# Mamba block, then two windowed-attention layers, over sixteen sequences

A Trainium2 kernel in raw Bass, and a series of changes to it. Each change is traced through the code, then its result is given.

`load` brings the weights into SBUF, `mamba(s, 0, None)` handles the first sequence alone, and each of the 15 trips of `nc.Fori(0, B - 1)` runs `layers` for sequence `i` merged with `mamba` for sequence `i + 1`; a last `layers` finishes sequence 15. Each stage is a list of `Op`s, and `run_block` turns it into one program per engine, where each op first waits on the semaphores of the ops in its `after` list. Four PSUM banks belong to `mamba` and four to `layers`, and `Bank.readers` names the ops that the next matmul into a bank waits for. Every `run_block` ends with a barrier, a `sem_clear` of `round_sems` on the sync engine and a second barrier, so counts restart at zero each round. The result goes through `o_buf` to `out` by one sync-engine store per call of `layers`, and the sync engine waits for that store before its part of the block ends.

## The inputs

The reference program's inputs, by name, type and shape:

~~~text
L0_attn_x: float32 [16, 512, 128]
L0_attn_in_proj_w: float32 [128, 512]
L0_attn_conv_w: float32 [256, 4]
L0_attn_conv_b: float32 [256]
L0_attn_x_proj_w: float32 [256, 40]
L0_attn_dt_proj_w: float32 [8, 256]
L0_attn_dt_proj_b: float32 [256]
L0_attn_A_log: float32 [256, 16]
L0_attn_D_param: float32 [256]
L0_attn_out_proj_w: float32 [256, 128]
L0_ffn_wqkv: float32 [2, 128, 1536]
L0_ffn_q_scale: float32 [2, 64]
L0_ffn_k_scale: float32 [2, 64]
L0_ffn_wo: float32 [2, 512, 128]
L0_ffn_ln_g: float32 [2, 128]
L0_ffn_ln_b: float32 [2, 128]
L0_ffn_w1: float32 [2, 128, 682]
L0_ffn_b1: float32 [2, 682]
L0_ffn_w2: float32 [2, 341, 128]
L0_ffn_b2: float32 [2, 128]
~~~

## The kernel

This version passes the check below.

~~~python
from contextlib import ExitStack
import numpy as np
import concourse.bass as bass
from concourse import mybir
F32 = mybir.dt.float32
BF16 = mybir.dt.bfloat16
I32 = mybir.dt.int32
ALU = mybir.AluOpType
ACT = mybir.ActivationFunctionType
AX = mybir.AxisListType.X
B, T, D = 16, 512, 128
P = 128
NT = T // P
DI, NH2 = 256, 2
NS, NCONV, RANK = 16, 4, 8
DEPTH, HEADS, DH, WIN = 2, 8, 64, 64
INNER = HEADS * DH
NC = INNER // P
HID = 341
HCH = [(0, 128), (128, 128), (256, HID - 256)]
EPS = 1e-5
NEG = -1.0e30
MAGIC = 0x5F3759DF
class Op:
    def __init__(self, engine, run, after, cost, sem, step):
        self.engine, self.run, self.cost, self.sem, self.step = engine, run, cost, sem, step
        self.after = [a for a in after if a is not None]
        self.value = None
        for a in self.after:
            a.waited = True
        self.waited = step == 16
class Stage:
    def __init__(self, sems):
        self.sems, self.ops = sems, []
    def add(self, engine, run, *after, cost=None, dma=None):
        cost = cost if cost is not None else {"pe": 0.3, "sp": 0.0}.get(engine, 0.6)
        self.ops.append(Op(engine, run, after, cost, dma or self.sems[engine], 16 if dma else 1))
        return self.ops[-1]
    def pe(self, run, *after, **k):
        return self.add("pe", run, *after, **k)
    def act(self, run, *after, **k):
        return self.add("act", run, *after, **k)
    def dve(self, run, *after, **k):
        return self.add("dve", run, *after, **k)
    def pool(self, run, *after, **k):
        return self.add("pool", run, *after, **k)
    def sp(self, run, dma, *after, **k):
        return self.add("sp", run, *after, dma=dma, **k)
class Bank:
    def __init__(self, tile):
        self.t, self.readers = tile, []
def merged(stages, lead):
    keyed = []
    for n, s in enumerate(stages):
        total = sum(o.cost for o in s.ops)
        at = 0.0
        for k, o in enumerate(s.ops):
            keyed.append((lead[n] + (1 - lead[n]) * at / total, n, k, o))
            at += o.cost
    return [o for *_, o in sorted(keyed, key=lambda x: x[:3])]
def run_block(nc, ops, sems):
    count = {}
    for o in ops:
        if o.waited:
            count[o.sem.num] = count.get(o.sem.num, 0) + o.step
            o.value = count[o.sem.num]
    def program(name):
        def body(e):
            seen = {}
            for o in ops:
                if o.engine != name:
                    continue
                for a in o.after:
                    if seen.get(a.sem.num, 0) < a.value:
                        seen[a.sem.num] = a.value
                        e.wait_ge(a.sem, a.value)
                last = o.run(e)
                if o.waited:
                    last.then_inc(o.sem, o.step)
        return body
    with nc.Block() as block:
        block.sync(program("sp"))
        block.gpsimd(program("pool"))
        block.scalar(program("act"))
        block.vector(program("dve"))
        block.tensor(program("pe"))
    nc.all_engine_barrier()
    nums = sorted(s.num for s in sems)
    assert nums == list(range(nums[0], nums[0] + len(nums)))
    nc.sync.sem_clear(range(nums[0], nums[-1] + 1))
    nc.all_engine_barrier()
def bcast(ap, shape):
    return ap.to_broadcast(shape)
def build(nc, a, out):
    with ExitStack() as ctx:
        def sb(name, shape, dt=F32):
            return ctx.enter_context(nc.sbuf_tensor(name, shape, dt))
        def sem(name):
            return ctx.enter_context(nc.semaphore(name))
        engines = ("pe", "act", "dve", "pool", "sp")
        m_sems = {e: sem(f"mamba_{e}") for e in engines}
        l_sems = {e: sem(f"layers_{e}") for e in engines}
        s_x = sem("x_loaded")
        s_w = sem("weights_loaded")
        s_out = sem("out_stored")
        s_vs = [sem(f"v_shifted_{n}") for n in range(DEPTH * 2)]
        round_sems = [*m_sems.values(), *l_sems.values(), s_x, s_w, s_out, *s_vs]
        mb = [Bank(ctx.enter_context(nc.psum_tensor(f"m_bank{n}", [P, T], F32))) for n in range(4)]
        lb = [Bank(ctx.enter_context(nc.psum_tensor(f"l_bank{n}", [P, T], F32))) for n in range(4)]
        ident = sb("ident", [P, P])
        identb = sb("identb", [P, P], BF16)
        shift = sb("shift", [P, 2, P])
        selb = sb("selb", [96, 2 * NS, P], BF16)
        maskb = sb("maskb", [P, NT * P], BF16)
        half = sb("half", [P, NT])
        w_in = sb("w_in", [P, 2 * DI])
        conv_w = sb("conv_w", [P, NH2, NCONV])
        conv_b = sb("conv_b", [P, NH2])
        w_x = sb("w_x", [P, NH2, RANK + 2 * NS])
        w_dt = sb("w_dt", [2 * NS + RANK, DI])
        dt_b = sb("dt_b", [P, NH2])
        a_neg = sb("a_neg", [P, NH2, NS])
        d_par = sb("d_par", [P, NH2])
        w_out = sb("w_out", [P, NH2, D])
        wqkv = sb("wqkv", [P, DEPTH, 3 * INNER])
        wo = sb("wo", [P, DEPTH, NC, D])
        ln_g = sb("ln_g", [P, DEPTH])
        ln_b = sb("ln_b", [P, DEPTH])
        w1 = sb("w1", [P, DEPTH, 2 * HID])
        b1 = sb("b1", [P, DEPTH, 6])
        w2 = sb("w2", [P, DEPTH, 3, D])
        tab = sb("tab", [P, DEPTH, 4, NT, DH])
        scl = sb("scl", [P, DEPTH, 4, DH])
        a_log = sb("a_log", [P, NH2, NS])
        x_in = sb("x_in", [P, NT, D])
        m_stat = sb("m_stat", [P, NT, 6])
        m_mv = sb("m_mv", [P, NT, 2])
        m_ve = sb("m_ve", [P, NT])
        m_rs = sb("m_rs", [P, NT])
        m_xn = sb("m_xn", [P, NT, D])
        xn_t = sb("xn_t", [P, T])
        x_pad = sb("x_pad", [P, NH2, NCONV - 1 + T])
        cv = sb("cv", [P, NH2, T])
        u = sb("u", [P, NH2, T])
        zs = sb("zs", [P, NH2, T])
        bc3 = sb("bc3", [96, T], BF16)
        bc_r1 = sb("bc_r1", [32, T])
        bc_mid = sb("bc_mid", [32, T], BF16)
        dt_r = sb("dt_r", [2 * NS + RANK, T])
        dt_abs = cv
        dt = sb("dt", [P, NH2, T])
        du = sb("du", [P, NH2, T])
        da = sb("da", [P, 2, NH2, T])
        dbu = sb("dbu", [P, NH2, T])
        hs = sb("hs", [P, 2, NH2, T])
        cs = sb("cs", [P, 2, T])
        gy = sb("gy", [P, 2, NH2, T])
        yg = cv
        x_next = sb("x_next", [P, NT, D])
        x_cur = sb("x_cur", [P, NT, D])
        xa = sb("xa", [P, NT, D])
        l_stat = sb("l_stat", [P, NT, 6])
        l_mv = sb("l_mv", [P, NT, 2])
        l_ve = sb("l_ve", [P, NT])
        l_rs = sb("l_rs", [P, NT])
        h_t = sb("h_t", [P, T])
        sq = sb("sq", [P, 2, INNER])
        ss = sb("ss", [P, NT, 2, HEADS])
        rn = sb("rn", [P, NT, 2, HEADS])
        rn_t = sb("rn_t", [P, NT, 2, HEADS])
        rq8 = sb("rq8", [P, NT, HEADS])
        m1 = sb("m1", [P, 2, INNER])
        m2 = sb("m2", [P, 2, INNER])
        qr = sb("qr", [P, NT, INNER])
        kr = sb("kr", [P, NT, INNER])
        v = sb("v", [P, NT, HEADS, DH + 1])
        vs = sb("vs", [P, NT, HEADS, DH + 1])
        q_t = sb("q_t", [P, NC, T])
        rot = q_t[:, 0:2, :].rearrange("p c (a t d) -> p (c a) t d", a=2, t=NT)
        k_t = sb("k_t", [P, NC, WIN + T])
        mx = sb("mx", [P, HEADS, NT])
        nb = sb("nb", [P, HEADS, NT])
        pr = m1[:, :, :].rearrange("p b (t k) -> p b t k", t=NT)
        p_t = m2
        rd = sb("rd", [P, HEADS, NT])
        o = qr
        o_t = q_t
        h2 = sb("h2", [P, NT, D])
        h2n = sb("h2n", [P, NT, D])
        h2_t = sb("h2_t", [P, T])
        ge = sb("ge", [P, 2, T])
        ff = sb("ff", [P, 3, T])
        o_buf = sb("o_buf", [P, NT, D])
        def load(s):
            loads = [
                (ident[:, :], a["c_ident"]),
                (shift[:, :, :], a["c_shift"].rearrange("a p n -> p a n")),
                (gy[0:96, 0, :, :].rearrange("p a b -> p (a b)"), a["c_sel"][:, 0:1024]),
                (gy[0:96, 1, :, :].rearrange("p a b -> p (a b)"), a["c_sel"][:, 1024:2048]),
                (hs[0:96, 0, :, :].rearrange("p a b -> p (a b)"), a["c_sel"][:, 2048:3072]),
                (hs[0:96, 1, :, :].rearrange("p a b -> p (a b)"), a["c_sel"][:, 3072:4096]),
                (cs[:, 0, :], a["c_mask"]),
                (w_in[:, :], a["L0_attn_in_proj_w"]),
                (w_x[:, :, 0:2 * NS], a["L0_attn_x_proj_w"][:, RANK:].rearrange("(h p) n -> p h n", p=P)),
                (w_x[:, :, 2 * NS:], a["L0_attn_x_proj_w"][:, 0:RANK].rearrange("(h p) n -> p h n", p=P)),
                (w_dt[2 * NS:, :], a["L0_attn_dt_proj_w"]),
                (w_out[:, :, :], a["L0_attn_out_proj_w"].rearrange("(h p) n -> p h n", p=P)),
                (conv_w[:, :, :], a["L0_attn_conv_w"].rearrange("(h p) k -> p h k", p=P)),
                (a_log[:, :, :], a["L0_attn_A_log"].rearrange("(h p) k -> p h k", p=P)),
                (wqkv[:, :, :], a["L0_ffn_wqkv"].rearrange("l p n -> p l n")),
                (w1[:, :, :], a["L0_ffn_w1"].rearrange("l p n -> p l n")),
                *((rot[:, q, :, :], a["c_rot"][q, :, :].rearrange("(t p) d -> p t d", p=P)) for q in range(4)),
            ]
            for dst, name in ((conv_b, "L0_attn_conv_b"), (dt_b, "L0_attn_dt_proj_b"), (d_par, "L0_attn_D_param")):
                loads.append((dst[:, :], a[name].rearrange("(h p) -> p h", p=P)))
            for dst, name in ((ln_g, "L0_ffn_ln_g"), (ln_b, "L0_ffn_ln_b")):
                loads.append((dst[:, :], a[name].rearrange("l p -> p l")))
            for l in range(DEPTH):
                loads.append((wo[:, l, :, :], a["L0_ffn_wo"][l, :, :].rearrange("(c p) n -> p c n", p=P)))
                for c, (c0, n) in enumerate(HCH):
                    loads.append((w2[0:n, l, c, :], a["L0_ffn_w2"][l, c0:c0 + n, :]))
                    for g in range(2):
                        src = a["L0_ffn_b1"][l:l + 1, g * HID + c0:g * HID + c0 + n]
                        loads.append((b1[0:n, l, 3 * g + c:3 * g + c + 1], src.rearrange("a p -> p a")))
                loads.append((w2[n:n + 1, l, 2, :], a["L0_ffn_b2"][l:l + 1, :]))
                for q, name in ((0, "L0_ffn_q_scale"), (2, "L0_ffn_k_scale")):
                    src = a[name][l:l + 1, :]
                    hd = DH // 2
                    for dst, piece in ((scl[:, l, q, :], src), (scl[:, l, q + 1, 0:hd], src[:, hd:DH]),
                                       (scl[:, l, q + 1, hd:DH], src[:, 0:hd])):
                        loads.append((dst, piece.to_broadcast([P, piece.shape[1]])))
            for n, (dst, src) in enumerate(loads):
                w = s.sp(lambda e, d=dst, r=src: e.dma_start(d, r, allow_slow_non_contiguous=True), s_w)
            s.dve(lambda e: e.memset(half[:, :], -0.5))
            s.dve(lambda e: e.memset(x_pad[:, :, 0:NCONV - 1], 0.0))
            s.dve(lambda e: e.memset(h_t[DH:, 0:1], 0.0))
            s.dve(lambda e: e.memset(k_t[:, :, 0:WIN], 0.0))
            s.dve(lambda e: e.memset(v[:, :, :, :], 1.0))
            s.dve(lambda e: e.memset(vs[0:WIN, 0, :, :], 0.0))
            s.dve(lambda e: e.memset(ff[:, 2, :], 1.0))
            s.dve(lambda e: e.tensor_copy(identb[:, :], ident[:, :]), w)
            s.dve(lambda e: e.tensor_copy(selb[:, 0:8, :].rearrange("p a b -> p (a b)"), gy[0:96, 0, :, :].rearrange("p a b -> p (a b)")), w)
            s.dve(lambda e: e.tensor_copy(selb[:, 8:16, :].rearrange("p a b -> p (a b)"), gy[0:96, 1, :, :].rearrange("p a b -> p (a b)")), w)
            s.dve(lambda e: e.tensor_copy(selb[:, 16:24, :].rearrange("p a b -> p (a b)"), hs[0:96, 0, :, :].rearrange("p a b -> p (a b)")), w)
            s.dve(lambda e: e.tensor_copy(selb[:, 24:32, :].rearrange("p a b -> p (a b)"), hs[0:96, 1, :, :].rearrange("p a b -> p (a b)")), w)
            s.dve(lambda e: e.tensor_copy(maskb[:, :], cs[:, 0, :]), w)
            for l in range(DEPTH):
                for q in range(4):
                    s.dve(lambda e, l=l, q=q: e.tensor_tensor(
                        tab[:, l, q, :, :], rot[:, q, :, :], bcast(scl[:, l, q:q + 1, :], [P, NT, DH]), ALU.mult), w)
            ex = s.act(lambda e: e.activation(a_neg[:, :, :], a_log[:, :, :], ACT.Exp), w)
            s.dve(lambda e: e.tensor_scalar(a_neg[:, :, :], a_neg[:, :, :], -1.0, None, ALU.mult), ex)
        def norm_scale(s, src, st, mv, ve, rs, *after):
            n = None
            for t in range(NT):
                n = s.dve(lambda e, t=t: e.bn_stats(st[:, t, :], src(t)), *after, cost=0.2)
            for t in range(NT):
                n2 = s.dve(lambda e, t=t: e.bn_aggr(mv[:, t, :], st[:, t, :]), n, cost=0.1)
            n3 = s.dve(lambda e: e.tensor_scalar(ve[:, :], mv[:, :, 1], EPS, None, ALU.add), n2, cost=0.1)
            return s.pool(lambda e: e.tensor_tensor(rs[:, :], ve[:, :], half[:, :], ALU.pow), n3, cost=1)
        def normalise(s, dst, src, mv, rs, *after):
            for t in range(NT):
                n = s.dve(lambda e, t=t: e.tensor_scalar(dst(t), src(t), mv[:, t, 0:1], rs[:, t:t + 1],
                                                         ALU.subtract, ALU.mult), *after, cost=0.2)
            return n
        def transposes(s, bank, src, *after):
            for n in range(4):
                last = s.pe(lambda e, n=n: e.transpose(bank.t[:, n * P:(n + 1) * P], src(n), ident[:, :]),
                            *after, *bank.readers, cost=0.11)
            return last
        def mamba(s, b, x_next_free):
            B0, B1, B2, B3 = mb
            for k in mb:
                k.readers = []
            ld = s.sp(lambda e: e.dma_start(x_in[:, :, :], a["L0_attn_x"][bass.ds(b, 1), :, :].rearrange(
                "b (t p) d -> p (b t) d", p=P)), s_x)
            rs = norm_scale(s, lambda t: x_in[:, t, :], m_stat, m_mv, m_ve, m_rs, ld)
            xn = normalise(s, lambda t: m_xn[:, t, :], lambda t: x_in[:, t, :], m_mv, m_rs, rs)
            tr = transposes(s, B0, lambda n: m_xn[:, n, :], xn)
            xt = s.act(lambda e: e.activation(xn_t[:, :], B0.t[:, :], ACT.Copy), tr)
            B0.readers = [xt]
            proj = []
            for c, bank in enumerate((B1, B2, B3, B0)):
                proj.append(s.pe(lambda e, c=c, bank=bank: e.matmul(
                    bank.t[:, :], w_in[:, c * P:(c + 1) * P], xn_t[:, :], start=True, stop=True),
                    xt, *bank.readers, cost=0.85))
            cv_done = []
            for h, bank in enumerate((B1, B2)):
                cp = s.act(lambda e, h=h, bank=bank: e.activation(
                    x_pad[:, h, NCONV - 1:], bank.t[:, :], ACT.Copy), proj[h])
                bank.readers = [cp]
                n = s.dve(lambda e, h=h: e.tensor_scalar(
                    cv[:, h, :], x_pad[:, h, NCONV - 1:], conv_w[:, h, NCONV - 1:NCONV], conv_b[:, h:h + 1],
                    ALU.mult, ALU.add), cp)
                for k in range(NCONV - 1):
                    n = s.dve(lambda e, h=h, k=k: e.scalar_tensor_tensor(
                        cv[:, h, :], x_pad[:, h, k:k + T], conv_w[:, h, k:k + 1], cv[:, h, :],
                        ALU.mult, ALU.add), n)
                cv_done.append(n)
            for h, bank in enumerate((B3, B0)):
                bank.readers = [s.act(lambda e, h=h, bank=bank: e.activation(zs[:, h, :], bank.t[:, :], ACT.Silu),
                                      proj[2 + h])]
            for h in range(NH2):
                us = s.act(lambda e, h=h: e.activation(u[:, h, :], cv[:, h, :], ACT.Silu), cv_done[h])
            for h in range(NH2):
                xp = s.pe(lambda e, h=h: e.matmul(B1.t[0:2 * NS + RANK, :], w_x[:, h, :], u[:, h, :],
                                                  start=h == 0, stop=h == 1), us, *B1.readers, cost=0.85)
            hi = s.act(lambda e: e.activation(bc3[0:32, :], B1.t[0:32, :], ACT.Copy), xp)
            dr = s.act(lambda e: e.activation(dt_r[32:40, :], B1.t[32:40, :], ACT.Copy), xp)
            r1 = s.dve(lambda e: e.tensor_tensor(bc_r1[:, :], B1.t[0:32, :], bc3[0:32, :], ALU.subtract),
                       hi, dr)
            B1.readers = [r1]
            mid = s.dve(lambda e: e.tensor_copy(bc_mid[:, :], bc_r1[:, :]), r1)
            mid3 = s.act(lambda e: e.activation(bc3[32:64, :], bc_r1[:, :], ACT.Copy), r1)
            lo = s.dve(lambda e: e.tensor_tensor(bc3[64:96, :], bc_r1[:, :], bc_mid[:, :], ALU.subtract), mid)
            dts = []
            for h, bank in enumerate((B2, B3)):
                dp = s.pe(lambda e, h=h, bank=bank: e.matmul(
                    bank.t[:, :], w_dt[32:40, h * P:(h + 1) * P], dt_r[32:40, :], start=True, stop=True),
                    dr, *bank.readers, cost=0.85)
                ab = s.act(lambda e, h=h, bank=bank: e.activation(
                    dt_abs[:, h, :], bank.t[:, :], ACT.Abs, bias=dt_b[:, h:h + 1]), dp)
                rl = s.dve(lambda e, h=h, bank=bank: e.tensor_scalar(
                    dt[:, h, :], bank.t[:, :], dt_b[:, h:h + 1], 0.0, ALU.add, ALU.max), ab)
                bank.readers = [rl]
                dts.append((ab, rl))
            exs = [s.act(lambda e, h=h: e.activation(dt_abs[:, h, :], dt_abs[:, h, :], ACT.Exp, scale=-1.0), dts[h][0])
                   for h in range(NH2)]
            lns = [s.act(lambda e, h=h: e.activation(dt_abs[:, h, :], dt_abs[:, h, :], ACT.Ln, bias=1.0), exs[h])
                   for h in range(NH2)]
            for h in range(NH2):
                dd = s.dve(lambda e, h=h: e.tensor_tensor(dt[:, h, :], dt[:, h, :], dt_abs[:, h, :], ALU.add),
                           lns[h], dts[h][1])
                dudone = s.dve(lambda e, h=h: e.tensor_tensor(du[:, h, :], dt[:, h, :], u[:, h, :], ALU.mult), dd)
            acc = (B0, B1)
            das, scans, gs, ys = {}, {}, {}, {}
            def sum_state(n):
                for h in range(NH2):
                    ys[n, h] = s.pe(lambda e, h=h: e.matmul(
                        acc[h].t[:, :], ident[:, :], gy[:, n % 2, h, :], start=n == 0, stop=n == NS - 1),
                        gs[n, h], *(acc[h].readers if n == 0 else []), cost=0.85)
            cscp = {}
            for n in range(NS):
                j = n % 2
                bb = s.pe(lambda e, n=n: e.matmul(B2.t[:, :], selb[:, n, :], bc3[:, :], start=True, stop=True),
                          hi, mid3, lo, *B2.readers, cost=0.22)
                cc = s.pe(lambda e, n=n: e.matmul(B3.t[:, :], selb[:, NS + n, :], bc3[:, :], start=True, stop=True),
                          *B3.readers, cost=0.22)
                for h in range(NH2):
                    das[n, h] = s.act(lambda e, n=n, h=h, j=j: e.activation(
                        da[:, j, h, :], dt[:, h, :], ACT.Exp, scale=a_neg[:, h, n:n + 1]),
                        dd, scans.get((n - 2, h)))
                cscp[n] = s.act(lambda e, j=j: e.activation(cs[:, j, :], B3.t[:, :], ACT.Copy),
                                cc, gs.get((n - 2, 1)))
                B3.readers = [cscp[n]]
                for h in range(NH2):
                    db = s.dve(lambda e, h=h: e.tensor_tensor(dbu[:, h, :], du[:, h, :], B2.t[:, :], ALU.mult),
                               bb, dudone)
                    scans[n, h] = s.dve(lambda e, h=h, j=j: e.tensor_tensor_scan(
                        hs[:, j, h, :], da[:, j, h, :], dbu[:, h, :], 0.0, ALU.mult, ALU.add),
                        db, das[n, h], gs.get((n - 2, h)))
                B2.readers = [db]
                for h in range(NH2):
                    gs[n, h] = s.pool(lambda e, h=h, j=j: e.tensor_tensor(
                        gy[:, j, h, :], hs[:, j, h, :], cs[:, j, :], ALU.mult),
                        scans[n, h], cscp[n], ys.get((n - 2, h)), cost=1.2)
                if n:
                    sum_state(n - 1)
            sum_state(NS - 1)
            for h in range(NH2):
                yd = s.dve(lambda e, h=h: e.scalar_tensor_tensor(
                    yg[:, h, :], u[:, h, :], d_par[:, h:h + 1], acc[h].t[:, :], ALU.mult, ALU.add), ys[NS - 1, h])
                acc[h].readers = [yd]
                yz = s.dve(lambda e, h=h: e.tensor_tensor(yg[:, h, :], yg[:, h, :], zs[:, h, :], ALU.mult), yd)
            for t in range(NT):
                for h in range(NH2):
                    op = s.pe(lambda e, t=t, h=h: e.matmul(
                        B2.t[:, t * P:(t + 1) * P], yg[:, h, t * P:(t + 1) * P], w_out[:, h, :],
                        start=h == 0, stop=h == 1), yz, *B2.readers, cost=0.21)
            rs = norm_scale(s, lambda t: B2.t[:, t * P:(t + 1) * P], m_stat, m_mv, m_ve, m_rs, op)
            xn = normalise(s, lambda t: m_xn[:, t, :], lambda t: B2.t[:, t * P:(t + 1) * P], m_mv, m_rs, rs)
            s.dve(lambda e: e.tensor_tensor(x_next[:, :, :], m_xn[:, :, :], x_in[:, :, :], ALU.add),
                  xn, x_next_free)
        def layers(s, b):
            for k in lb:
                k.readers = []
            L0, L1, L2, L3 = lb
            first = s.dve(lambda e: e.tensor_copy(x_cur[:, :, :], x_next[:, :, :]))
            rs = norm_scale(s, lambda t: x_cur[:, t, :], l_stat, l_mv, l_ve, l_rs, first)
            x_done = normalise(s, lambda t: xa[:, t, :], lambda t: x_cur[:, t, :], l_mv, l_rs, rs)
            for l in range(DEPTH):
                x_done = layer(s, l, x_done)
            rs = norm_scale(s, lambda t: xa[:, t, :], l_stat, l_mv, l_ve, l_rs, x_done)
            xn = normalise(s, lambda t: xa[:, t, :], lambda t: xa[:, t, :], l_mv, l_rs, rs)
            wr = s.dve(lambda e: e.tensor_tensor(o_buf[:, :, :], xa[:, :, :], x_cur[:, :, :], ALU.add), xn)
            store = s.sp(lambda e: e.dma_start(out[bass.ds(b, 1), :, :].rearrange(
                "b (t p) d -> p (b t) d", p=P), o_buf[:, :, :]), s_out, wr)
            s.add("sp", lambda e: None, store)
            return first
        def layer(s, l, x_done):
            L0, L1, L2, L3 = lb
            tr = transposes(s, L0, lambda n: xa[:, n, :], x_done)
            c0 = s.act(lambda e: e.activation(h_t[0:DH, :], L0.t[0:DH, :], ACT.Copy), tr)
            c1 = s.act(lambda e: e.activation(h_t[DH:, 1:T], L0.t[DH:, 0:T - 1], ACT.Copy), tr)
            L0.readers = [c1]
            ring, at = [L1, L2, L3, L0], 0
            sq_read = {}
            m_read = {}
            added = {0: [], 1: []}
            for t in range(NT):
                for part in range(3):
                    bank = ring[at % 4]
                    at += 1
                    mm = s.pe(lambda e, t=t, part=part, bank=bank: e.matmul(
                        bank.t[:, :], h_t[:, t * P:(t + 1) * P], wqkv[:, l, part * INNER:(part + 1) * INNER],
                        start=True, stop=True), c0, c1, *bank.readers, cost=0.85)
                    if part == 2:
                        vc = s.act(lambda e, t=t, bank=bank: e.activation(
                            v[:, t, :, 0:DH], bank.t[:, :].rearrange("p (h d) -> p h d", h=HEADS), ACT.Copy), mm)
                        bank.readers = [vc]
                        continue
                    sqd = s.act(lambda e, part=part, bank=bank: e.activation(sq[:, part, :], bank.t[:, :], ACT.Square),
                                mm, sq_read.get(part))
                    sq_read[part] = red = s.dve(lambda e, t=t, part=part: e.tensor_reduce(
                        ss[:, t, part, :], sq[:, part, :].rearrange("p (h d) -> p h d", h=HEADS), AX, ALU.add), sqd)
                    q4 = bank.t[:, :].rearrange("p (h a d) -> p h a d", h=HEADS, a=2)
                    def table(n, t=t):
                        return bcast(tab[:, l, n, t:t + 1, :], [P, HEADS, DH]).rearrange("p h (a d) -> p h a d", a=2)
                    ma = s.dve(lambda e, q4=q4, part=part, tb=table(2 * part): e.tensor_tensor(
                        m1[:, part, :].rearrange("p (h a d) -> p h a d", h=HEADS, a=2), q4, tb, ALU.mult),
                        sqd, m_read.get(part))
                    mc = s.dve(lambda e, q4=q4, part=part, tb=table(2 * part + 1): e.tensor_tensor(
                        m2[:, part, :].rearrange("p (h a d) -> p h a d", h=HEADS, a=2), q4[:, :, ::-1, :], tb,
                        ALU.mult), sqd)
                    bank.readers = [mc]
                    dst = (qr, kr)[part]
                    m_read[part] = ad = s.pool(lambda e, t=t, part=part, dst=dst: e.tensor_tensor(
                        dst[:, t, :], m1[:, part, :], m2[:, part, :], ALU.add), mc, cost=1.2)
                    added[part].append(ad)
            v1 = s.sp(lambda e: e.dma_start(vs[0:WIN, 1:NT, :, :], v[WIN:, 0:NT - 1, :, :]), s_vs[2 * l], vc)
            v2 = s.sp(lambda e: e.dma_start(vs[WIN:, :, :, :], v[0:WIN, :, :, :]), s_vs[2 * l + 1], vc)
            flat = lambda x: x[:, :, :, :].rearrange("p t a h -> p (t a h)")
            n = s.dve(lambda e: e.tensor_scalar(flat(ss), flat(ss), 1e-24, None, ALU.max), red, cost=0.13)
            n = s.dve(lambda e: e.tensor_single_scalar(flat(rn_t).bitcast(I32), flat(ss).bitcast(I32), 1,
                                                       ALU.arith_shift_right), n, cost=0.13)
            n = s.dve(lambda e: e.tensor_scalar(flat(rn).bitcast(I32), flat(rn_t).bitcast(I32), -1.0, float(MAGIC),
                                                ALU.mult, ALU.add), n, cost=0.13)
            for _ in range(3):
                n = s.dve(lambda e: e.scalar_tensor_tensor(flat(rn_t), flat(ss), -0.5, flat(rn), ALU.mult, ALU.mult),
                          n, cost=0.13)
                n = s.dve(lambda e: e.tensor_tensor(flat(rn_t), flat(rn_t), flat(rn), ALU.mult), n, cost=0.13)
                n = s.dve(lambda e: e.scalar_tensor_tensor(flat(rn), flat(rn_t), 1.5, flat(rn), ALU.add, ALU.mult),
                          n, cost=0.13)
            q8 = s.dve(lambda e: e.tensor_scalar(rq8[:, :, :], rn[:, :, 0, :], 8.0, None, ALU.mult), n, cost=0.1)
            for t in range(NT):
                kn = s.dve(lambda e, t=t: e.tensor_tensor(
                    kr[:, t, :].rearrange("p (h d) -> p h d", h=HEADS), kr[:, t, :].rearrange("p (h d) -> p h d", h=HEADS),
                    bcast(rn[:, t, 1, :].unsqueeze(2), [P, HEADS, DH]), ALU.mult), n, added[1][t])
            qt, kt = {}, {}
            for c in range(NC):
                for dst, src, w, done in ((q_t, qr, added[0][-1], qt), (k_t, kr, kn, kt)):
                    bank = ring[at % 4]
                    at += 1
                    tr = transposes(s, bank, lambda n, c=c, src=src: src[:, n, c * P:(c + 1) * P], w)
                    off = T if dst is q_t else WIN + T
                    done[c] = s.act(lambda e, c=c, dst=dst, off=off, bank=bank: e.activation(
                        dst[:, c, off - T:off], bank.t[:, :], ACT.Copy), tr)
                    bank.readers = [done[c]]
            sc, exps, pts, avs, o_done = {}, {}, {}, {}, {}
            s_bank = lambda h: (L0, L1)[h % 2]
            def scores(hd):
                c, r = hd // 2, DH * (hd % 2)
                bank = s_bank(hd)
                s.pe(lambda e: e.matmul(bank.t[:, :], identb[:, :], maskb[:, :], start=True, stop=False,
                                        skip_group_check=True), *bank.readers, cost=0.22)
                for p in range(NT):
                    for j in range(2):
                        sc[hd] = s.pe(lambda e, p=p, j=j: e.matmul(
                            bank.t[WIN * j:WIN * j + WIN, p * P:(p + 1) * P],
                            q_t[r:r + DH, c, p * P + WIN * j:p * P + WIN * j + WIN],
                            k_t[r:r + DH, c, p * P + WIN * j:p * P + WIN * j + P],
                            start=False, stop=True, skip_group_check=True), qt[c], kt[c], cost=0.15)
            scores(0)
            for hd in range(HEADS):
                j2 = hd % 2
                if hd + 1 < HEADS:
                    scores(hd + 1)
                bank = s_bank(hd)
                mxd = s.dve(lambda e, hd=hd, bank=bank: e.tensor_reduce(
                    mx[:, hd, :], bank.t[:, :].rearrange("p (t k) -> p t k", t=NT), AX, ALU.max), sc[hd])
                nbd = s.dve(lambda e, hd=hd: e.scalar_tensor_tensor(
                    nb[:, hd, :], mx[:, hd, :], -1.0, rq8[:, :, hd], ALU.mult, ALU.mult), mxd, q8, cost=0.1)
                for p in range(NT):
                    exps[hd] = s.act(lambda e, hd=hd, p=p, bank=bank, j2=j2: e.activation(
                        pr[:, j2, p, :], bank.t[:, p * P:(p + 1) * P], ACT.Exp, bias=nb[:, hd, p:p + 1],
                        scale=rq8[:, p, hd:hd + 1]), nbd, pts.get(hd - 2), cost=0.35)
                bank.readers = [exps[hd]]
                pts[hd] = tr = transposes(s, L2, lambda n, j2=j2: pr[:, j2, n, :], exps[hd])
                if hd % 2:
                    pc = s.dve(lambda e, j2=j2: e.tensor_copy(p_t[:, j2, :], L2.t[:, :]), tr, avs.get(hd - 2))
                else:
                    pc = s.act(lambda e, j2=j2: e.activation(p_t[:, j2, :], L2.t[:, :], ACT.Copy), tr, avs.get(hd - 2))
                L2.readers = [pc]
                ot = L3.t[:, 0:NT * (DH + 1)].rearrange("p (t d) -> p t d", t=NT)
                for p in range(NT):
                    for j in range(2):
                        avs[hd] = s.pe(lambda e, hd=hd, p=p, j=j, j2=j2, ot=ot: e.matmul(
                            ot[WIN * j:WIN * j + WIN, p, :],
                            p_t[:, j2, p * P + WIN * j:p * P + WIN * j + WIN],
                            (vs, v)[j][:, p, hd, :], start=True, stop=True), pc, v1, v2, *L3.readers, cost=0.11)
                rc = s.dve(lambda e, hd=hd, ot=ot: e.reciprocal(rd[:, hd, :], ot[:, :, DH]), avs[hd], cost=0.12)
                od = s.dve(lambda e, hd=hd, ot=ot: e.tensor_tensor(
                    o[:, :, hd * DH:(hd + 1) * DH], ot[:, :, 0:DH],
                    bcast(rd[:, hd, :].unsqueeze(2), [P, NT, DH]), ALU.mult), rc, cost=0.33)
                L3.readers = [od]
            oc = {}
            for c in range(NC):
                bank = (L0, L1, L2, L0)[c]
                tr = transposes(s, bank, lambda n, c=c: o[:, n, c * P:(c + 1) * P], od)
                oc[c] = s.act(lambda e, c=c, bank=bank: e.activation(o_t[:, c, :], bank.t[:, :], ACT.Copy), tr)
                bank.readers = [oc[c]]
            for t in range(NT):
                for c in range(NC):
                    mm = s.pe(lambda e, t=t, c=c: e.matmul(
                        L3.t[:, t * P:(t + 1) * P], o_t[:, c, t * P:(t + 1) * P], wo[:, l, c, :],
                        start=c == 0, stop=c == NC - 1), oc[c], *L3.readers, cost=0.21)
            tm = lambda bank: bank.t[:, :].rearrange("p (t d) -> p t d", t=NT)
            x2 = s.dve(lambda e: e.tensor_tensor(xa[:, :, :], xa[:, :, :], tm(L3), ALU.add), mm)
            L3.readers = [x2]
            sh = L0.t[:, 0:NT * DH].rearrange("p (t d) -> p t d", t=NT)
            s.pe(lambda e: e.matmul(sh, shift[:, 0, :], xa[:, :, DH:], start=True, stop=False,
                                    skip_group_check=True), x2, *L0.readers, cost=0.43)
            mm = s.pe(lambda e: e.matmul(sh[:, 1:, :], shift[:, 1, :], xa[:, 0:NT - 1, DH:], start=False, stop=True,
                                         skip_group_check=True), cost=0.32)
            ha = s.pool(lambda e: e.tensor_copy(h2[:, :, 0:DH], xa[:, :, 0:DH]), x2)
            hb = s.act(lambda e: e.activation(h2[:, :, DH:], sh, ACT.Copy), mm, cost=0.35)
            L0.readers = [hb]
            rs = norm_scale(s, lambda t: h2[:, t, :], l_stat, l_mv, l_ve, l_rs, ha, hb)
            hn = normalise(s, lambda t: h2n[:, t, :], lambda t: h2[:, t, :], l_mv, l_rs, rs)
            tr = transposes(s, L1, lambda n: h2n[:, n, :], hn)
            ht = s.act(lambda e: e.activation(h2_t[:, :], L1.t[:, :], ACT.Identity, bias=ln_b[:, l:l + 1],
                                              scale=ln_g[:, l:l + 1]), tr)
            L1.readers = [ht]
            ge_read = {}
            for c, (c0_, n) in enumerate(HCH):
                ab, gb = ((L2, L3), (L0, L1), (L2, L3))[c]
                mg = s.pe(lambda e, c0_=c0_, n=n, gb=gb: e.matmul(
                    gb.t[0:n, :], w1[:, l, HID + c0_:HID + c0_ + n], h2_t[:, :], start=True, stop=True),
                    ht, *gb.readers, cost=0.85)
                ma = s.pe(lambda e, c0_=c0_, n=n, ab=ab: e.matmul(
                    ab.t[0:n, :], w1[:, l, c0_:c0_ + n], h2_t[:, :], start=True, stop=True),
                    ht, *ab.readers, cost=0.85)
                gd = s.act(lambda e, c=c, n=n, gb=gb: e.activation(
                    ge[0:n, c % 2, :], gb.t[0:n, :], ACT.Gelu, bias=b1[0:n, l, 3 + c:4 + c]), mg, ge_read.get(c % 2))
                gb.readers = [gd]
                ge_read[c % 2] = fd = s.dve(lambda e, c=c, n=n, ab=ab: e.scalar_tensor_tensor(
                    ff[0:n, c, :], ab.t[0:n, :], b1[0:n, l, c:c + 1], ge[0:n, c % 2, :], ALU.add, ALU.mult), ma, gd)
                ab.readers = [fd]
            for t in range(NT):
                for c, (c0_, n) in enumerate(HCH):
                    k = n + (c == 2)
                    mm = s.pe(lambda e, t=t, c=c, k=k: e.matmul(
                        L0.t[:, t * P:(t + 1) * P], ff[0:k, c, t * P:(t + 1) * P], w2[0:k, l, c, :],
                        start=c == 0, stop=c == 2), fd, *L0.readers, cost=0.21)
            x3 = s.dve(lambda e: e.tensor_tensor(xa[:, :, :], xa[:, :, :], tm(L0), ALU.add), mm)
            L0.readers = [x3]
            return x3
        s = Stage(m_sems)
        load(s)
        run_block(nc, s.ops, round_sems)
        s = Stage(m_sems)
        mamba(s, 0, None)
        run_block(nc, s.ops, round_sems)
        with nc.Fori(0, B - 1) as i:
            sl, sm = Stage(l_sems), Stage(m_sems)
            x_cur_copied = layers(sl, i)
            mamba(sm, i + 1, x_cur_copied)
            run_block(nc, merged([sl, sm], LEAD), round_sems)
        s = Stage(l_sems)
        layers(s, B - 1)
        run_block(nc, s.ops, round_sems)
LEAD = [0.0, 0.03]
_INS = ["L0_attn_x", "L0_attn_in_proj_w", "L0_attn_conv_w", "L0_attn_conv_b", "L0_attn_x_proj_w",
        "L0_attn_dt_proj_w", "L0_attn_dt_proj_b", "L0_attn_A_log", "L0_attn_D_param", "L0_attn_out_proj_w",
        "L0_ffn_wqkv", "L0_ffn_q_scale", "L0_ffn_k_scale", "L0_ffn_wo", "L0_ffn_ln_g", "L0_ffn_ln_b",
        "L0_ffn_w1", "L0_ffn_b1", "L0_ffn_w2", "L0_ffn_b2"]
def constants():
    f = np.float32
    c = {"c_ident": np.eye(P, dtype=f)}
    sh = np.zeros((2, P, P), f)
    sh[0, np.arange(P - 1), np.arange(1, P)] = 1
    sh[1, P - 1, 0] = 1
    c["c_shift"] = sh
    sel = np.zeros((96, 2 * NS, P), f)
    for part in range(3):
        for r in range(2 * NS):
            sel[32 * part + r, r, :] = 1
    c["c_sel"] = sel.reshape(96, 2 * NS * P)
    q, k = np.arange(P)[:, None], np.arange(P)[None, :]
    i = q % WIN
    bad = (i + WIN < k) | (i + WIN > k + WIN)
    m = np.zeros((P, NT, P), bool)
    m[:] = bad[:, None, :]
    m[0:WIN, 0, 0:WIN] = True
    c["c_mask"] = np.where(m, f(NEG), f(0)).reshape(P, NT * P)
    hi = np.arange(0, DH, 2, dtype=f)
    inv = f(1) / f(10000.0) ** (hi / f(DH))
    t = np.arange(T, dtype=f)
    fr = np.concatenate([t[:, None] * inv[None, :]] * 2, -1)
    base = (hi + f(0.4 * DH)) / f(1.4 * DH)
    power = (t - T // 2) / f(WIN // 2)
    sc = np.concatenate([base[None, :] ** power[:, None]] * 2, -1)
    sign = np.where(np.arange(DH) < DH // 2, f(-1), f(1))
    cos, sin = np.cos(fr), np.sin(fr) * sign
    c["c_rot"] = np.stack([cos * sc, sin * sc, cos / sc, sin / sc]).astype(f)
    return c
def kernel(**inputs):
    import concourse.bacc as _bacc
    from concourse.bass_utils import run_bass_kernel_spmd as _run
    nc = _bacc.Bacc("TRN2", target_bir_lowering=False, num_devices=1)
    arrays, aps = {}, {}
    for name, x in [*((n, inputs[n]) for n in _INS), *constants().items()]:
        x = np.ascontiguousarray(x)
        arrays[f"in_{name}"] = x
        aps[name] = nc.dram_tensor(f"in_{name}", x.shape, mybir.dt.from_np(x.dtype), kind="ExternalInput").ap()
    out = nc.dram_tensor("out_dram", (B, T, D), F32, kind="ExternalOutput").ap()
    build(nc, aps, out)
    r = _run(nc, [arrays], core_ids=[0])
    return r.results[0]["out_dram"]
~~~

## The check

Each version is built for the chip and then run in the instruction-level simulator with its race detector on. The run must end, and the outputs must be finite and agree with the reference within bounds. A version can fail by a data race (a PSUM bank conflict among them), a semaphore race, a deadlock, NaN or inf, wrong values, a read of memory that it has not written, or a refusal by the build. The simulator fills memory that was never written with NaN and refuses most reads of bytes that still belong to an earlier tile.

## Change 1, to the kernel above

~~~diff
--- before.py
+++ after.py
@@ -102,9 +102,9 @@
         l_sems = {e: sem(f"layers_{e}") for e in engines}
         s_x = sem("x_loaded")
         s_w = sem("weights_loaded")
+        s_vs = [sem(f"v_shifted_{n}") for n in range(DEPTH * 2)]
+        round_sems = [*m_sems.values(), *l_sems.values(), s_x, s_w, *s_vs]
         s_out = sem("out_stored")
-        s_vs = [sem(f"v_shifted_{n}") for n in range(DEPTH * 2)]
-        round_sems = [*m_sems.values(), *l_sems.values(), s_x, s_w, s_out, *s_vs]
         mb = [Bank(ctx.enter_context(nc.psum_tensor(f"m_bank{n}", [P, T], F32))) for n in range(4)]
         lb = [Bank(ctx.enter_context(nc.psum_tensor(f"l_bank{n}", [P, T], F32))) for n in range(4)]
         ident = sb("ident", [P, P])
@@ -392,10 +392,13 @@
                 x_done = layer(s, l, x_done)
             rs = norm_scale(s, lambda t: xa[:, t, :], l_stat, l_mv, l_ve, l_rs, x_done)
             xn = normalise(s, lambda t: xa[:, t, :], lambda t: xa[:, t, :], l_mv, l_rs, rs)
-            wr = s.dve(lambda e: e.tensor_tensor(o_buf[:, :, :], xa[:, :, :], x_cur[:, :, :], ALU.add), xn)
+            def write(e):
+                e.wait_ge(s_out, b * 16)
+                return e.tensor_tensor(o_buf[:, :, :], xa[:, :, :], x_cur[:, :, :], ALU.add)
+            wr = s.dve(write, xn)
             store = s.sp(lambda e: e.dma_start(out[bass.ds(b, 1), :, :].rearrange(
                 "b (t p) d -> p (b t) d", p=P), o_buf[:, :, :]), s_out, wr)
-            s.add("sp", lambda e: None, store)
+            store.step = 16
             return first
         def layer(s, l, x_done):
             L0, L1, L2, L3 = lb
@@ -579,6 +582,7 @@
         s = Stage(l_sems)
         layers(s, B - 1)
         run_block(nc, s.ops, round_sems)
+        nc.sync.wait_ge(s_out, 16 * B)
 LEAD = [0.0, 0.03]
 _INS = ["L0_attn_x", "L0_attn_in_proj_w", "L0_attn_conv_w", "L0_attn_conv_b", "L0_attn_x_proj_w",
         "L0_attn_dt_proj_w", "L0_attn_dt_proj_b", "L0_attn_A_log", "L0_attn_D_param", "L0_attn_out_proj_w",
~~~

The change takes `s_out` out of `round_sems`, replaces the in-round wait on the store with a wait for `b * 16` before `o_buf` is written, and adds a final wait for `16 * B`. Two things are to be checked: whether each write of `o_buf` starts only after the previous store has finished reading it, and whether `s_out` keeps its count across every `sem_clear`.

`write` runs on VectorE and waits for `b * 16` before its `tensor_tensor` fills `o_buf`. Before round `b` exactly `b` stores have been issued, each worth 16. Store `b` itself waits for `wr`, so it cannot add to the count early, and only one store is ever in flight. A count of `b * 16` therefore means that all 16 engine shares of every earlier store have landed, which includes their reads of `o_buf`. In round 0 the threshold is 0 and no store exists.

`round_sems` now holds `m_sems`, `l_sems`, `s_x`, `s_w` and the four `s_vs`, 16 semaphores in all. The `assert` in `run_block` requires their numbers to be consecutive, so the range given to `sem_clear` contains nothing else. `s_out` is outside it and keeps its count, and a store still in flight at the clear loses nothing.

The 15 loop trips and the last `layers` add 16 * 16 = 256. The final `nc.sync.wait_ge(s_out, 16 * B)` asks for 256, so the last store has landed before the kernel ends.

Verdict: it passes the check.

Result: the version passed the check.

## Change 2, on top of change 1

~~~diff
--- before.py
+++ after.py
@@ -307,9 +307,8 @@
                                                   start=h == 0, stop=h == 1), us, *B1.readers, cost=0.85)
             hi = s.act(lambda e: e.activation(bc3[0:32, :], B1.t[0:32, :], ACT.Copy), xp)
             dr = s.act(lambda e: e.activation(dt_r[32:40, :], B1.t[32:40, :], ACT.Copy), xp)
-            r1 = s.dve(lambda e: e.tensor_tensor(bc_r1[:, :], B1.t[0:32, :], bc3[0:32, :], ALU.subtract),
-                       hi, dr)
-            B1.readers = [r1]
+            r1 = s.dve(lambda e: e.tensor_tensor(bc_r1[:, :], B1.t[0:32, :], bc3[0:32, :], ALU.subtract), hi)
+            B1.readers = [r1, dr]
             mid = s.dve(lambda e: e.tensor_copy(bc_mid[:, :], bc_r1[:, :]), r1)
             mid3 = s.act(lambda e: e.activation(bc3[32:64, :], bc_r1[:, :], ACT.Copy), r1)
             lo = s.dve(lambda e: e.tensor_tensor(bc3[64:96, :], bc_r1[:, :], bc_mid[:, :], ALU.subtract), mid)
@@ -431,11 +430,11 @@
                         return bcast(tab[:, l, n, t:t + 1, :], [P, HEADS, DH]).rearrange("p h (a d) -> p h a d", a=2)
                     ma = s.dve(lambda e, q4=q4, part=part, tb=table(2 * part): e.tensor_tensor(
                         m1[:, part, :].rearrange("p (h a d) -> p h a d", h=HEADS, a=2), q4, tb, ALU.mult),
-                        sqd, m_read.get(part))
+                        mm, m_read.get(part))
                     mc = s.dve(lambda e, q4=q4, part=part, tb=table(2 * part + 1): e.tensor_tensor(
                         m2[:, part, :].rearrange("p (h a d) -> p h a d", h=HEADS, a=2), q4[:, :, ::-1, :], tb,
-                        ALU.mult), sqd)
-                    bank.readers = [mc]
+                        ALU.mult), mm)
+                    bank.readers = [sqd, mc]
                     dst = (qr, kr)[part]
                     m_read[part] = ad = s.pool(lambda e, t=t, part=part, dst=dst: e.tensor_tensor(
                         dst[:, t, :], m1[:, part, :], m2[:, part, :], ALU.add), mc, cost=1.2)
~~~

The change lets `r1` start without `dr`, and `ma` and `mc` without `sqd`, and adds `dr` and `sqd` to the readers of their banks. Two things are to be checked: whether `sqd` on ScalarE and `ma` and `mc` on VectorE may read one PSUM bank with no order between them, and whether every later matmul into these banks waits for all their readers.

`sqd` on ScalarE and `ma` and `mc` on VectorE read the same 128 partitions of one bank, and `ma` and `mc` now name `mm` in place of `sqd`. Between them stands `red`, a VectorE op added before `ma` with `sqd` in its `after` list. `merged` keeps each stage's own order, so VectorE's program waits for `sqd` before it reaches `ma`. The reads are ordered through that wait. `r1` on VectorE and `dr` on ScalarE are unordered in `B1`, but `r1` reads partitions 0 to 31 and `dr` 32 to 39. Those are different 32-partition quadrants, which two engines may use at once.

For the ring banks, `bank.readers = [sqd, mc]` names the ScalarE reader and the last VectorE reader, with `ma` ahead of `mc` in VectorE's FIFO. The next `mm`, or the next `transposes`, into the bank takes `*bank.readers`.

`B1.readers = [r1, dr]`, and the next matmul into `B1` is the one for `h == 1` in `sum_state(0)`, which waits for `acc[h].readers`. `dp` still waits for `dr` itself.

Verdict: it passes the check.

Result: the version passed the check.

## Change 3, on top of change 1

~~~diff
--- before.py
+++ after.py
@@ -180,8 +180,8 @@
         k_t = sb("k_t", [P, NC, WIN + T])
         mx = sb("mx", [P, HEADS, NT])
         nb = sb("nb", [P, HEADS, NT])
-        pr = m1[:, :, :].rearrange("p b (t k) -> p b t k", t=NT)
-        p_t = m2
+        pr = sb("pr", [P, 2, NT, P])
+        p_t = sb("p_t", [P, 2, T])
         rd = sb("rd", [P, HEADS, NT])
         o = qr
         o_t = q_t
~~~

The change gives `pr` and `p_t` their own SBUF tensors in place of views of `m1` and `m2`. Two things are to be checked: whether the two added tensors fit in SBUF beside all the other allocations, and whether the waits on `pts` and `avs` order every reuse of `pr` and `p_t`, the second layer included.

The version it starts from makes `pr` a view of `m1` and `p_t` another name of `m2`, so they cost nothing. The new tensors cost 2 * 4 * 128 * 4 = 4096 and 2 * 512 * 4 = 4096 bytes in every partition. The Trainium skill's page "SBUF — State Buffer" gives 224 KiB per partition less 16 KiB of DMA scratch, about 212,800 bytes usable. The `sb` tensors add up to 211568 bytes without the two, so about 1,200 are left before any padding. With them, the tensors from `ident` through `ge` already take 211568 bytes. `ff`, the next one, needs 3 * 512 * 4 = 6144 and cannot be placed.

The ordering would hold. `exps` waits for `pts.get(hd - 2)` before it reuses a half of `pr`, and `pc` for `avs.get(hd - 2)` before it reuses a half of `p_t`. The second layer starts from `x_done`, behind all the first layer's `avs`.

None of this is reached. All tensors are allocated before `load(s)`, so the build refuses the kernel at `ff = sb("ff", [P, 3, T])`.

Verdict: the build refuses it.

Result: the version was refused by the build.

~~~text
AssertionError: ran out of SBUF while allocating tensor ff (dt.float32[128, 3, 512]); need 6144B, have 1024B (base=228320, top=229344)
  line 631, in kernel: build(nc, aps, out)
  line 192, in build: ff = sb("ff", [P, 3, T])
  line 97, in sb: return ctx.enter_context(nc.sbuf_tensor(name, shape, dt))
~~~

## Change 4, on top of change 1

~~~diff
--- before.py
+++ after.py
@@ -393,7 +393,7 @@
             rs = norm_scale(s, lambda t: xa[:, t, :], l_stat, l_mv, l_ve, l_rs, x_done)
             xn = normalise(s, lambda t: xa[:, t, :], lambda t: xa[:, t, :], l_mv, l_rs, rs)
             def write(e):
-                e.wait_ge(s_out, b * 16)
+                e.wait_ge(s_out, (b + 1) * 16)
                 return e.tensor_tensor(o_buf[:, :, :], xa[:, :, :], x_cur[:, :, :], ALU.add)
             wr = s.dve(write, xn)
             store = s.sp(lambda e: e.dma_start(out[bass.ds(b, 1), :, :].rearrange(
@@ -570,6 +570,7 @@
             return x3
         s = Stage(m_sems)
         load(s)
+        nc.sync.sem_inc(s_out, 16)
         run_block(nc, s.ops, round_sems)
         s = Stage(m_sems)
         mamba(s, 0, None)
@@ -582,7 +583,7 @@
         s = Stage(l_sems)
         layers(s, B - 1)
         run_block(nc, s.ops, round_sems)
-        nc.sync.wait_ge(s_out, 16 * B)
+        nc.sync.wait_ge(s_out, 16 * (B + 1))
 LEAD = [0.0, 0.03]
 _INS = ["L0_attn_x", "L0_attn_in_proj_w", "L0_attn_conv_w", "L0_attn_conv_b", "L0_attn_x_proj_w",
         "L0_attn_dt_proj_w", "L0_attn_dt_proj_b", "L0_attn_A_log", "L0_attn_D_param", "L0_attn_out_proj_w",
~~~

The change raises `s_out` by 16 before the first `run_block`, and raises the threshold in `write` to `(b + 1) * 16` and the final one to `16 * (B + 1)`. Two things are to be checked: whether the wait in `write` holds until every earlier store from `o_buf` has completed, and whether `s_out` reaches `16 * (B + 1)` exactly when the last store has landed.

`nc.sync.sem_inc(s_out, 16)` raises the count before the first block, and `round_sems` does not list `s_out`, so no `sem_clear` removes it. Before round `b`, `b` stores have been issued. When all have landed the count is 16 + 16 * b, which is the `(b + 1) * 16` that `write` asks for. Store `b` is issued only after `wr`, and the previous threshold let no older store stay open, so one store at most is in flight and no partial count of another can fill the sum. `write` reaches `o_buf` only when every earlier store is complete. In round 0 the threshold of 16 is met by the initial increment.

The kernel makes 15 stores in the loop and one after it, 16 * 16 = 256. With the initial 16 the count ends at 272, and `16 * (B + 1)` is 272.

Before the last store `s_out` stands at 256, so the final wait lacks exactly that store's 16 increments. All 16 must arrive, one per DMA engine, before the sync engine passes, and they do arrive because the store depends only on `wr`.

Verdict: it passes the check.

Result: the version passed the check.

## Change 5, to the kernel above

~~~diff
--- before.py
+++ after.py
@@ -567,6 +567,7 @@
             return x3
         s = Stage(m_sems)
         load(s)
+        nc.sync.sem_inc(s_out, 16)
         run_block(nc, s.ops, round_sems)
         s = Stage(m_sems)
         mamba(s, 0, None)
@@ -579,6 +580,7 @@
         s = Stage(l_sems)
         layers(s, B - 1)
         run_block(nc, s.ops, round_sems)
+        nc.sync.wait_ge(s_out, 16 * (B + 1))
 LEAD = [0.0, 0.03]
 _INS = ["L0_attn_x", "L0_attn_in_proj_w", "L0_attn_conv_w", "L0_attn_conv_b", "L0_attn_x_proj_w",
         "L0_attn_dt_proj_w", "L0_attn_dt_proj_b", "L0_attn_A_log", "L0_attn_D_param", "L0_attn_out_proj_w",
~~~

The change raises `s_out` by 16 before the first `run_block` and waits for `16 * (B + 1)` after the last, with `s_out` still in `round_sems`. Two things are to be checked: whether the initial 16 and the stores' increments survive each `sem_clear` up to the final wait, and whether each round's wait on `store` is met only by that round's store.

`nc.sync.sem_inc(s_out, 16)` sets the count to 16 before the first `run_block`, whose ops are those of `load`. `round_sems` lists `s_out`, so the `sem_clear` at that block's end takes it back to 0. The block of `mamba(s, 0, None)` clears it again. Each later round adds 16 by its store and clears it, so neither the initial 16 nor any store's increments live past their own block. After the last `run_block` the count is 0.

Within a round the wait is sound. The round begins with `s_out` at 0, `store.value` is 16, and only that round's store can supply it. The store is therefore complete before the clear, and `o_buf` is free for the next round.

The added wait asks for `16 * (B + 1)`, which is 272. The sync engine stands at it after the last clear; the `sem_inc` and all 16 stores are behind it, and no engine has another increment to issue. The count stays 0 against 272, and the kernel deadlocks.

Verdict: it deadlocks.

Result: the version deadlocked.

~~~text
DeadlockException: Deadlock detected!
simulate(): machine quiescent with 1 timeline(s) still parked — deadlock:
  The program has branches, so an instruction said to be still to come may never run.
  Core 0: SP is stuck at I-4290 (EventSemaphore, just after kernel.py:90): out_stored (Sem112) is 0 and must be >= 272. Everything found on this core that adds to it has run; SP I-2950 (DMACopy, kernel.py:396) is the last in program order.
~~~

## Change 6, to the kernel above

~~~diff
--- before.py
+++ after.py
@@ -102,9 +102,9 @@
         l_sems = {e: sem(f"layers_{e}") for e in engines}
         s_x = sem("x_loaded")
         s_w = sem("weights_loaded")
+        s_vs = [sem(f"v_shifted_{n}") for n in range(DEPTH * 2)]
+        round_sems = [*m_sems.values(), *l_sems.values(), s_x, s_w, *s_vs]
         s_out = sem("out_stored")
-        s_vs = [sem(f"v_shifted_{n}") for n in range(DEPTH * 2)]
-        round_sems = [*m_sems.values(), *l_sems.values(), s_x, s_w, s_out, *s_vs]
         mb = [Bank(ctx.enter_context(nc.psum_tensor(f"m_bank{n}", [P, T], F32))) for n in range(4)]
         lb = [Bank(ctx.enter_context(nc.psum_tensor(f"l_bank{n}", [P, T], F32))) for n in range(4)]
         ident = sb("ident", [P, P])
@@ -567,6 +567,7 @@
             return x3
         s = Stage(m_sems)
         load(s)
+        nc.sync.sem_inc(s_out, 16)
         run_block(nc, s.ops, round_sems)
         s = Stage(m_sems)
         mamba(s, 0, None)
@@ -579,6 +580,7 @@
         s = Stage(l_sems)
         layers(s, B - 1)
         run_block(nc, s.ops, round_sems)
+        nc.sync.wait_ge(s_out, 16 * (B + 1))
 LEAD = [0.0, 0.03]
 _INS = ["L0_attn_x", "L0_attn_in_proj_w", "L0_attn_conv_w", "L0_attn_conv_b", "L0_attn_x_proj_w",
         "L0_attn_dt_proj_w", "L0_attn_dt_proj_b", "L0_attn_A_log", "L0_attn_D_param", "L0_attn_out_proj_w",
~~~

The change takes `s_out` out of `round_sems`, raises it by 16 before the first `run_block`, and waits for `16 * (B + 1)` after the last. Two things are to be checked: whether the wait on `store` in each round holds until that round's store has finished reading `o_buf`, and whether `s_out` reaches `16 * (B + 1)` once all stores have landed.

`store.value` is 16 in every round, since `run_block` counts from an empty `count`, and `sem_inc` has already put 16 into `s_out`. The wait on `store` is thus met at once in every round and holds nothing back. `o_buf` is ordered by other lines. One round later `avs` waits for `v1` and `v2`, `od` waits for `avs` through `rc`, and `wr` follows on that chain. `v1` and `v2` are issued on the sync queue behind the old store. By row counts of 64 and 128, all three spread over all 16 DMA engines. The Trainium skill's page "DMA: Bandwidth & Descriptors" states that within one queue of an engine a later descriptor's completion means that the earlier one has finished reading. So `o_buf` has been read before `wr` rewrites it.

`s_out` is outside `round_sems`, so nothing resets it. The initial 16 and 16 stores of 16 make 272, and `16 * (B + 1)` is 272. The final wait passes only when all increments of all 16 stores are in, so every row of `out` has landed before the kernel ends.

Verdict: it passes the check.

Result: the version passed the check.

## Change 7, on top of change 1

~~~diff
--- before.py
+++ after.py
@@ -582,7 +582,6 @@
         s = Stage(l_sems)
         layers(s, B - 1)
         run_block(nc, s.ops, round_sems)
-        nc.sync.wait_ge(s_out, 16 * B)
 LEAD = [0.0, 0.03]
 _INS = ["L0_attn_x", "L0_attn_in_proj_w", "L0_attn_conv_w", "L0_attn_conv_b", "L0_attn_x_proj_w",
         "L0_attn_dt_proj_w", "L0_attn_dt_proj_b", "L0_attn_A_log", "L0_attn_D_param", "L0_attn_out_proj_w",
~~~

The change removes the sync engine's wait for `s_out` to reach `16 * B` after the last `run_block`. Two things are to be checked: whether the last store to `out` is known to have completed before the kernel ends, and whether the wait for `b * 16` in `write` orders every rewrite of `o_buf` after the previous store.

In the last round `b` is 15. `write` waits for 240 on VectorE, the 16 each of stores 0 to 14, and the sync engine then waits for `wr` and issues the store that brings `s_out` from 240 to 256. `store` appears in no op's `after` list. The barriers in `run_block` order engines, not the sync engine's DMAs, and `s_out` is not among the semaphores that `sem_clear` resets. After the deleted line no instruction waits for 256.

Earlier rounds are in order. Each `write` asks for `b * 16`, which needs all `b` previous stores complete, and store `b` comes only after its `wr`. One store at most is in flight, and `o_buf` is never rewritten under one.

That order comes from the next round's `write`, and sequence 15 has no next round. The sync engine issues its store, passes the barriers and reaches the end while 16 increments are still due. No engine is ordered after them, so the kernel can end with `out[15]` not yet landed: a semaphore race at the program's end.

Verdict: it fails with a semaphore race.

Result: the version failed with a semaphore race.

~~~text
SemaphoreRace: The program ends on core 0 but no engine of the core is ordered after these semaphore increments. Wait for each on core 0 before the program ends (a plain Pool drain also waits for Pool's own DMAs):
  semaphore $116 out_stored: SP (I-2951) (incremented it to 256)
~~~
